# A change to a kernel

A Trainium2 kernel in Tile. Each change is traced through the code before it is run; then its result is given, and at the end why.

## The inputs

From the reference program:

~~~python
kernel_name = 'mk_decoder_preln_d2_seqx_r4_3b2358'
~~~

The reference program's inputs, by name, type and shape:

~~~text
x: float32 [16, 112, 512]
ctx_2048: float32 [16, 375, 512]
mask_BxSx4224_bf0: bool [16, 112, 1056]
L0_attn_weight_qkv: float32 [768, 512]
L0_attn_weight_proj: float32 [512, 512]
L0_xattn_ln_w: float32 [512]
L0_xattn_ln_b: float32 [512]
L0_xattn_wq: float32 [2048, 512]
L0_xattn_wq_scale: float32 []
L0_xattn_q_in_scale: float32 [512]
L0_xattn_wqx: float32 [2048, 512]
L0_xattn_wqx_scale: float32 []
L0_xattn_qx_in_scale: float32 [512]
L0_xattn_wk: float32 [1024, 512]
L0_xattn_wk_scale: float32 []
L0_xattn_k_in_scale: float32 [512]
L0_xattn_wv: float32 [1024, 512]
L0_xattn_wv_scale: float32 []
L0_xattn_v_in_scale: float32 [512]
L0_xattn_w_kv_x: float32 [2048, 512]
L0_xattn_qln_w: float32 [128]
L0_xattn_qln_b: float32 [128]
L0_xattn_kln_w: float32 [128]
L0_xattn_kln_b: float32 [128]
L0_xattn_qxln_w: float32 [128]
L0_xattn_qxln_b: float32 [128]
L0_xattn_kxln_w: float32 [128]
L0_xattn_kxln_b: float32 [128]
L0_xattn_wproj: float32 [512, 4096]
L0_xattn_proj_w_scale: float32 []
L0_xattn_proj_in_scale: float32 []
L0_xattn_proj_smooth: float32 [4096]
L0_ffn_gate_w: float32 [512, 8]
L0_ffn_w1: float32 [8, 512, 448]
L0_ffn_w2: float32 [8, 448, 512]
L0_ffn_w3: float32 [8, 512, 448]
L0_ffn_sw1: float32 [512, 448]
L0_ffn_sw2: float32 [448, 512]
L0_ffn_sw3: float32 [512, 448]
L0_ffn_expert_bias: float32 [8]
L1_attn_Wq: float32 [512, 512]
L1_attn_bq: float32 [512]
L1_attn_Wk: float32 [512, 512]
L1_attn_bk: float32 [512]
L1_attn_Wv: float32 [512, 512]
L1_attn_bv: float32 [512]
L1_attn_Wo: float32 [512, 512]
L1_attn_bo: float32 [512]
L1_xattn_wq: float32 [512, 512]
L1_xattn_wk: float32 [512, 512]
L1_xattn_wv: float32 [512, 512]
L1_xattn_wo: float32 [512, 512]
L1_ffn_W_up: float32 [2048, 512]
L1_ffn_W_gate: float32 [2048, 512]
L1_ffn_W_down: float32 [512, 2048]
~~~

## The kernel

This version passes the check below. Parts that the changes do not touch are left out, as marked.

~~~python
import math
from contextlib import ExitStack
import concourse.bass as bass
import concourse.tile as tile
from concourse import mybir
# ... lines 6 to 11 stand in the diff
AF = mybir.ActivationFunctionType
ALU = mybir.AluOpType
AX = mybir.AxisListType
PSUM = bass.MemoryType.PSUM
DRAM = bass.MemoryType.DRAM
P = 128
B, S, D = 16, 112, 512
SC = 375
CC = 125
NCH = 3
KC = D // P
GB = 4
NB = B // GB
NT = GB * S
E, HID = 8, 448
HC = 112
MW = 2 * KC * HID + 4 * D
MT = (2 * B * S + E * (P - 1)) // P
FQ = 4
SLOTS, SLOT = 4, 6144
NEG = -1.0e30
EPS = 1e-5
ROUND = 1.5 * 2.0**23
FP8_MAX = 448.0
V_LNW, V_LNB, V_INS, V_QLN, V_KLN, V_QXLN, V_KXLN, V_SMOOTH, V_BQ, V_BK, V_END = (
    0, 4, 8, 24, 26, 28, 30, 32, 64, 68, 72,
)
S_WQ, S_WK, S_WV, S_WQX, S_PIN, S_PW, S_END = 0, 1, 2, 3, 4, 5, 6
def bc(ap, shape):
    return ap.to_broadcast(shape)
class Ctx:
    pass
def chunks(slot, at, c, n, rows=P):
    return slot[:rows, at : at + c * n].rearrange("p (c n) -> p c n", c=c)
def row_stats(k, rows, t):
    nc, n = k.nc, len(rows)
    st = k.small.tile([t, n, 6], F32, tag="bn_st", name="bn_st")
    mv = k.small.tile([t, n, 2], F32, tag="bn_mv", name="bn_mv")
    rs = k.small.tile([t, n], F32, tag="bn_rs", name="bn_rs")
    for i, r in enumerate(rows):
        nc.vector.bn_stats(st[:, i, :], r)
        nc.vector.bn_aggr(mv[:, i, :], st[:, i, :])
    nc.scalar.activation(rs, mv[:, :, 1], AF.Sqrt, bias=k.eps[:t])
    nc.vector.reciprocal(rs, rs)
    return mv, rs
def normalize(k, dst, src, mv, rs, i):
    k.nc.vector.tensor_scalar(
        dst, src, mv[:, i, 0:1], rs[:, i : i + 1], ALU.subtract, ALU.mult
    )
def transposed(k, src, t):
    ps = k.psum.tile([P, KC, t], F32, tag="tr", name="ps_xt", bufs=2)
    for c in range(KC):
        k.nc.tensor.transpose(ps[:, c, :], src[:, c * P : (c + 1) * P], k.ident[:t, :t])
    return ps
def block_xt(k, wk, rows, t):
    nc = k.nc
    xt = wk.tile([P, KC, len(rows) * t], F32, tag="xt", name="xt", bufs=2)
    mv, rs = row_stats(k, rows, t)
    for i, r in enumerate(rows):
        xn = wk.tile([t, D], F32, tag="xn", name="xn", bufs=2)
        normalize(k, xn, r, mv, rs, i)
        nc.scalar.copy(xt[:, :, i * t : (i + 1) * t], transposed(k, xn, t))
    return xt
def softmax_rows(k, wk, ps, t, n, kk, scale, mask):
    nc = k.nc
    sc = wk.tile([t, n, kk], F32, tag="sm_s", name="sm_s", bufs=3)
    mx = k.small.tile([t, n], F32, tag="sm_m", name="sm_m")
    sm = k.small.tile([t, n], F32, tag="sm_d", name="sm_d")
    if mask is not None:
        nc.vector.scalar_tensor_tensor(
            sc, ps, scale, bc(mask.unsqueeze(1), [t, n, kk]), ALU.mult, ALU.add
        )
        src, scale = sc, 1.0
    else:
        src = ps
    nc.vector.tensor_reduce(mx, src, AX.X, ALU.max)
    nc.vector.tensor_tensor(sc, src, bc(mx.unsqueeze(2), [t, n, kk]), ALU.subtract)
    nc.scalar.activation(sc, sc, AF.Exp, scale=scale)
    nc.vector.tensor_reduce(sm, sc, AX.X, ALU.add)
    nc.vector.reciprocal(sm, sm)
    nc.gpsimd.tensor_tensor(sc, sc, bc(sm.unsqueeze(2), [t, n, kk]), ALU.mult)
    return sc
def narrow_heads(k, wk, xt, t, ng, qw, q_evac, kw, k_evac, v_of, scale, mask):
    nc, n = k.nc, ng * t
    at = wk.tile([P, KC, GB * t], F32, tag="at", name="at", bufs=2)
    for g in range(KC):
        qp = k.psum.tile([P, 512], F32, tag="mm", name="ps_q", bufs=3)
# ... lines 99 to 102 left out
        qt = wk.tile([P, GB * t], F32, tag="qt", name="qt", bufs=2)
        q_evac(qt[:, :n], qp[:, :n], g)
        kp = k.psum.tile([P, 512], F32, tag="mm", name="ps_k", bufs=3)
# ... lines 106 to 118 left out
            ps = k.psum.tile([t, 4, t], F32, tag="sc", name="ps_s", bufs=2)
            nc.tensor.matmul(ps, qt[:, tok], kd[:, :, tok], start=True, stop=True)
            pr = softmax_rows(k, wk, ps, t, 4, t, scale, mask)
            pt = k.psum.tile([t, 4, t], F32, tag="tr", name="ps_pt", bufs=2)
            for j in range(4):
                nc.tensor.transpose(pt[:, j, :], pr[:, j, :], k.ident[:t, :t])
            ptt = wk.tile([t, 4, t], F32, tag="ptt", name="ptt", bufs=2)
            nc.scalar.copy(ptt, pt)
            av = k.psum.tile([P, t], F32, tag="acc", name="ps_av", bufs=1)
# ... lines 128 to 134 left out
def out_rows(k, at, w, i, t, nk=KC):
    po = k.psum.tile([t, D], F32, tag="mm", name="ps_o", bufs=3)
# ... lines 137 to 147 left out
def stage_attn0(k):
    nc, slot = k.nc, k.slots["attn0", 0]
    wq = chunks(slot, 0, KC, 512)
    wkk = chunks(slot, 2048, KC, 128)
    wv = chunks(slot, 2560, KC, 128)
    wo = chunks(slot, 3072, KC, 512)
    with k.tc.tile_pool(name="s1", bufs=1) as wk:
# ... lines 155 to 171 left out
        rows = [k.x_rows[:, i, :] for i in range(total)]
        for i, row in enumerate(rows):
            nc.scalar.dma_start(out=row, in_=k.a["x_sb"][i * P : (i + 1) * P, :])
        for t0 in range(0, total, GB):
# ... lines 176 to 179 left out
                pv = k.psum.tile([P, P], F32, tag="mm", name="ps_v", bufs=3)
# ... lines 181 to 193 left out
            for i in range(ng):
                po = out_rows(k, at, wo, i, P)
                row = rows[t0 + i]
                nc.vector.tensor_tensor(row, row, po, ALU.add)
                nc.sync.dma_start(
                    out=k.x_dram[(t0 + i) * P : (t0 + i + 1) * P, :], in_=row
                )
    load_next(k)
def load_residual(k):
    rows = k.x_dram.rearrange("(s b) d -> b s d", b=B)
    for b in range(B):
        k.nc.sync.dma_start(out=k.x[:, b, :], in_=rows[b])
def to_fp8(k, y, m, t):
    nc = k.nc
    nc.vector.tensor_scalar(y, y, FP8_MAX, -FP8_MAX, ALU.min, ALU.max)
    nc.vector.tensor_scalar(m.bitcast(U16), y.bitcast(U16), 0x7F80, None, ALU.bitwise_and)
    nc.vector.tensor_scalar(m, m, 2.0**-6, 1.5 * 2.0**20, ALU.max, ALU.mult)
    nc.vector.tensor_tensor(t, y, m, ALU.add)
    nc.vector.tensor_tensor(t, t, m, ALU.subtract)
def head_norm(k, wk, x, t, n):
    nc = k.nc
    mean = k.small.tile([t, n], F32, tag=f"hn_m{n}", name="hn_m")
    var = k.small.tile([t, n], F32, tag=f"hn_v{n}", name="hn_v")
    sq = wk.tile([t, n, P], F32, tag="sq", name="sq", bufs=1)
    nc.vector.tensor_reduce(mean, x, AX.X, ALU.add)
    nc.vector.tensor_scalar(mean, mean, 1.0 / P, None, ALU.mult)
    nc.vector.tensor_tensor(x, x, bc(mean.unsqueeze(2), [t, n, P]), ALU.subtract)
    nc.scalar.activation(sq, x, AF.Square)
    nc.vector.tensor_reduce(var, sq, AX.X, ALU.add)
    nc.scalar.activation(var, var, AF.Sqrt, bias=k.eps[:t], scale=1.0 / P)
    nc.vector.reciprocal(var, var)
    nc.gpsimd.tensor_tensor(x, x, bc(var.unsqueeze(2), [t, n, P]), ALU.mult)
def scaled_shift(k, dst, src, at):
    k.nc.scalar.activation(
        dst, src, AF.Identity, bias=k.vec[:, at + 1 : at + 2], scale=k.vec[:, at : at + 1]
    )
def project_heads(k, wk, av, acc, wp, h0, first, last):
    nc = k.nc
    y = wk.tile([P, 4, S], BF16, tag="cat_y", name="cat_y", bufs=2)
    m = wk.tile([P, 4, S], BF16, tag="cat_m", name="cat_m", bufs=2)
    t = wk.tile([P, 4, S], F32, tag="cat_t", name="cat_t", bufs=2)
    nc.vector.tensor_tensor(
        y, av, bc(k.r_smooth[:, h0 : h0 + 4].unsqueeze(2), [P, 4, S]), ALU.mult
    )
    to_fp8(k, y, m, t)
    for h in range(4):
        nc.tensor.matmul(
            acc, t[:, h, :], wp[:, h, :], start=first and h == 0, stop=last and h == 3
        )
def add_scaled(k, b, acc):
# ... lines 244 to 331 stand in the diff
    nc.vector.tensor_reduce(mx, src, AX.X, ALU.max)
    nc.vector.tensor_scalar(mx, mx, -scale, None, ALU.mult)
    nc.scalar.activation(dst, src, AF.Exp, bias=mx, scale=scale, accum_out=sums)
def stage_fp8_cross(k):
    nc = k.nc
    slots = [k.slots["cross", q] for q in range(4)]
    scale = 1.0 / math.sqrt(P)
    with k.tc.tile_pool(name="s2b", bufs=1) as wk:
        for b in range(B):
            xq = wk.tile([P, KC, S], F32, tag="xq", name="xq", bufs=2)
# ... lines 342 to 344 left out
            acc = k.psum.tile([S, D], F32, tag="acc", name="ps_acc", bufs=1)
# ... lines 346 to 352 left out
                pq = k.psum.tile([S, 512], F32, tag="mm", name="ps_q", bufs=3)
# ... lines 354 to 360 left out
                    pkv = k.psum.tile([CC, 4, P], F32, tag="mm", name="ps_kv", bufs=3)
# ... lines 362 to 370 left out
                qt = wk.tile([P, 4, S], F32, tag="qt", name="qt", bufs=2)
                ps = k.psum.tile([P, 4, S], F32, tag="tr", name="ps_t", bufs=2)
# ... lines 373 to 375 left out
                kt = wk.tile([P, 2, SC], F32, tag="kt", name="kt", bufs=2)
                for g in range(2):
                    ps = k.psum.tile([P, NCH, CC], F32, tag="tr", name="ps_t", bufs=2)
# ... lines 379 to 386 left out
                    ps = k.psum.tile([S, SC], F32, tag="sc", name="ps_s", bufs=2)
                    nc.tensor.matmul(ps, qt[:, h, :], kt[:, h // 2, :], start=True, stop=True)
                    pr = wk.tile([S, SC], F32, tag="pr", name="pr", bufs=6)
# ... lines 390 to 396 left out
                ptt = wk.tile([CC, NCH, 4, S], F32, tag="ptt", name="ptt", bufs=1)
                for ch in range(NCH):
                    pt = k.psum.tile([CC, 4, S], F32, tag="tr", name="ps_pt", bufs=2)
# ... lines 400 to 404 left out
                av = k.psum.tile([P, 4, S], F32, tag="mm", name="ps_av", bufs=3)
# ... lines 406 to 420 left out
    bias = wk.tile([S, E], F32, tag="gbias", name="gbias")
    nc.sync.dma_start(out=bias, in_=k.a["gate_bias"].partition_broadcast(S))
    sh = [S, B, E]
# ... lines 424 to 431 left out
    ps = k.psum.tile(sh, F32, tag="acc", name="ps_g", bufs=1)
# ... lines 433 to 471 left out
    sh = [S, B, E]
# ... lines 473 to 481 left out
    within = k.psum.tile(sh, F32, tag="acc", name="ps_w", bufs=1)
# ... lines 483 to 485 left out
    per_b = k.psum.tile(sh, F32, tag="acc", name="ps_b", bufs=1)
    nc.tensor.matmul(per_b, ones, sel, start=True, stop=True)
    tot = new("g_tot", sh)
# ... lines 489 to 503 left out
    first = new("g_first", [S, E])
    nc.vector.tensor_tensor(first, end, nt, ALU.subtract)
    tiles = new("g_ti", [S, MT])
    nc.gpsimd.iota(
        tiles, pattern=[[1, MT]], base=0, channel_multiplier=0, allow_small_or_imprecise_dtypes=True
# ... lines 509 to 524 left out
    tab = k.psum.tile([P, 2, MT], F32, tag="acc", name="ps_tab", bufs=1)
    slots = []
# ... lines 527 to 537 left out
        slot = new(f"g_slot{i}", [S, B], I32)
        nc.vector.scalar_tensor_tensor(slot, t, float(P), pos, ALU.mult, ALU.add)
        slots.append(slot)
        what = new(f"g_what", [S, B, 2, MT])
        at = what[:, :, 0, :]
# ... lines 543 to 561 left out
    idx, weight = new("g_idx", [P, MT], I32), new("g_w", [P, MT])
# ... lines 563 to 569 left out
def moe_weights(slot):
    return (
        chunks(slot, 0, KC, HID), chunks(slot, KC * HID, KC, HID),
        chunks(slot, 2 * KC * HID, 4, D, HC),
    )
def shared_expert(k, wk, xt, g):
    nc = k.nc
    w1, w3, w2 = moe_weights(k.slots["shared", 0])
    tok = slice(g * NT, (g + 1) * NT)
    hs = []
    for f in range(4):
        cols = slice(f * HC, (f + 1) * HC)
        p1 = k.psum.tile([HC, NT], F32, tag="sc", name="ps_1", bufs=2)
        p3 = k.psum.tile([HC, NT], F32, tag="mm", name="ps_3", bufs=3)
        for pp, w in ((p1, w1), (p3, w3)):
            for c in range(KC):
                nc.tensor.matmul(pp, w[:, c, cols], xt[:, c, tok], start=c == 0, stop=c == 3)
        sl = wk.tile([P, NT], F32, tag="sl", name="sl", bufs=2)
# ... lines 588 to 591 left out
    for i in range(GB):
        b = g * GB + i
        po = k.psum.tile([S, D], F32, tag="mm", name="ps_o", bufs=3)
        for f in range(4):
            nc.tensor.matmul(
# ... lines 597 to 605 stand in the diff
    nc.scalar.copy(xt, transposed(k, xg, P))
    p1 = k.psum.tile([P, HID], F32, tag="sc", name="ps_1", bufs=2)
    p3 = k.psum.tile([P, HID], F32, tag="mm", name="ps_3", bufs=3)
    for pp, w in ((p1, w1), (p3, w3)):
        for c in range(KC):
            nc.tensor.matmul(pp, xt[:, c, :], w[:, c, :], start=c == 0, stop=c == 3)
    gate = weight[:, j : j + 1]
    sl = wk.tile([P, HID], F32, tag="sl", name="sl", bufs=2)
# ... lines 614 to 619 stand in the diff
    ht = wk.tile([HC, 4, P], F32, tag="ht", name="ht", bufs=2)
    nc.vector.tensor_copy(ht, ps)
    po = k.psum.tile([P, D], F32, tag="mm", name="ps_y", bufs=3)
# ... lines 623 to 629 stand in the diff
    with k.tc.tile_pool(name="s3", bufs=1) as wk:
        xt = wk.tile([P, KC, B * S], F32, tag="xts", name="xts")
        for g in range(NB):
            rows = [k.x[:, g * GB + i, :] for i in range(GB)]
            mv, rs = row_stats(k, rows, S)
            for i in range(GB):
                b = g * GB + i
                xn = wk.tile([P, D], F32, tag="row", name="xn", bufs=5)[:S]
# ... lines 638 to 641 left out
        idx, weight, slots, expert = routes(k, wk, hot, gate)
        for g in range(NB // 2):
            shared_expert(k, wk, xt, g)
        k.order = [n for n in range(SLOTS) if n != k.order[k.turn]]
        for j in range(MT):
            e = nc.sync.value_load(expert[:, j : j + 1], min_val=0, max_val=E - 1)
            slot = new_slot(k, "expert")
# ... lines 649 to 671 stand in the diff
        nc.gpsimd.memset(mask, 0.0)
        nc.gpsimd.affine_select(
            out=mask, in_=mask, pattern=[[-1, S]], compare_op=ALU.is_ge, fill=NEG,
            base=0, channel_multiplier=1,
        )
        rows = wk.tile([S, 2, D], F32, tag="rows", name="rows")
        nc.sync.dma_start(out=rows, in_=k.a["attn1_rows"].partition_broadcast(S))
        diagonals(k, wk, NT)
        def q_evac(dst, src, g):
            nc.vector.tensor_scalar(
                dst, src, k.vec[:, V_BQ + g : V_BQ + g + 1], root, ALU.add, ALU.mult
            )
        def k_evac(dst, src, g, j):
# ... lines 685 to 690 stand in the diff
                pv = out_rows(k, xt, wv, i, S)
                nc.vector.tensor_tensor(vn[:, i, :], pv, rows[:, 0, :], ALU.add)
            at = narrow_heads(
                k, wk, xt, S, GB,
# ... lines 695 to 699 left out
            for i in range(GB):
                b = g * GB + i
                po = out_rows(k, at, wo, i, S)
# ... lines 703 to 716 stand in the diff
            kt = wk.tile([P, KC, NT], F32, tag="kt", name="kt")
            for n, (dst, w) in enumerate(((qt, wq), (kt, wkk))):
                for f in range(KC):
                    pp = k.psum.tile([P, NT], F32, tag="mm", name="ps_p", bufs=3)
                    for c in range(KC):
                        nc.tensor.matmul(
                            pp, w[:, c, f * P : (f + 1) * P], xt[:, c, :],
# ... lines 724 to 734 stand in the diff
                nc.sync.dma_start(
                    out=cn, in_=k.a["ctx_2048"][b].rearrange("(a p) d -> p a d", p=CC)
                )
                vn = wk.tile([S, D], F32, tag="vn", name="vn", bufs=2)
                nc.scalar.copy(vn, out_rows(k, xt, wv, i, S))
                ps = k.psum.tile([S, SC + S], F32, tag="sc", name="ps_s", bufs=2)
# ... lines 741 to 748 left out
                pr = wk.tile([S, SC + S], F32, tag="pr", name="pr", bufs=2)
# ... lines 750 to 753 left out
                pt = k.psum.tile([CC, 4, S], F32, tag="tr", name="ps_pt", bufs=2)
# ... lines 755 to 759 left out
                ptt = wk.tile([CC, 4, S], F32, tag="ptt", name="ptt", bufs=2)
# ... lines 761 to 763 left out
                for f in range(KC):
# ... lines 765 to 769 left out
                    nc.tensor.matmul(
                        av[:, f, :], vn[:, cols], ptt[:S, NCH, :], start=False, stop=True
                    )
                at = wk.tile([P, KC, S], F32, tag="at", name="at", bufs=2)
# ... lines 774 to 855 stand in the diff
    at = 0
    for src in parts:
        n = src.shape[1]
        k.nc.sync.dma_start(out=slot[:, at : at + n], in_=src)
        at += n
# ... lines 861 to 871 stand in the diff
    stage_cross1, stage_ffn,
)
@with_exitstack
def program(ctx: ExitStack, tc: tile.TileContext, a, out):
# ... lines 876 to 880 left out
    k.wpool = ctx.enter_context(tc.tile_pool(name="weights", bufs=1))
    k.small = ctx.enter_context(tc.tile_pool(name="small", bufs=3))
    k.psum = ctx.enter_context(tc.tile_pool(name="psum", bufs=1, space=PSUM))
    dram = ctx.enter_context(tc.tile_pool(name="dram", bufs=1, space=DRAM))
# ... lines 885 to 890 stand in the diff
    k.eps = const.tile([P, 1], F32, tag="eps", name="eps")
    nc.gpsimd.memset(k.eps, EPS)
    k.vec = const.tile([P, V_END], F32, tag="vec", name="vec")
    nc.scalar.dma_start(out=k.vec, in_=a["vecs"])
# ... lines 895 to 897 left out
    nc.vector.reciprocal(k.r_ins, k.vec[:, V_INS : V_INS + 16])
    k.r_smooth = const.tile([P, 32], F32, tag="r_smooth", name="r_smooth")
    nc.vector.reciprocal(k.r_smooth, k.vec[:, V_SMOOTH : V_SMOOTH + 32])
    k.c_proj = const.tile([P, 1], F32, tag="c_proj", name="c_proj")
# ... lines 902 to 911 stand in the diff
    import numpy as np
    c = np.ascontiguousarray
    def kxm(w):
        n, kk = w.shape
        return w.T.reshape(kk // P, P, n).transpose(1, 0, 2)
    def pack(*parts):
        return np.concatenate([w.reshape(P, -1) for w in parts], axis=1)
# ... lines 919 to 922 left out
    def four(w, q):
        n = w.shape[0] // 4
        return w[n * q : n * (q + 1)]
# ... lines 926 to 941 left out
    got = {
# ... lines 943 to 947 left out
        "cross_w": np.stack([cross_w(q) for q in range(4)]),
        "ffn_w": np.stack([ffn_w(q) for q in range(FQ)]),
        "vecs": np.concatenate([v.reshape(-1, P).T for v in cols], axis=1),
        "scalars": np.stack([i[f"L0_xattn_{n}"].reshape(()) for n in scalars])[None],
# ... lines 952 to 960 stand in the diff
    w1, w2, w3, sw1, sw2, sw3 = (i[f"L0_ffn_{n}"] for n in ("w1", "w2", "w3", "sw1", "sw2", "sw3"))
    got["L0_ffn_gate_w"] = i["L0_ffn_gate_w"]
    got["shared_w"] = expert_w(sw1, sw3, sw2)[None]
    got["moe_w"] = np.stack([expert_w(w1[e], w3[e], w2[e]) for e in range(E)])
# ... lines 965 to 980 left out
~~~

## The check

Each version is built for the chip and then run in the instruction-level simulator with its race detector on. The run must end, and the outputs must be finite and agree with the reference within bounds. A version can fail by a data race, a semaphore race, a deadlock, NaN or inf, wrong values, a read of memory that it has not written, or a refusal by the build. The simulator fills memory that was never written with NaN and refuses most reads of bytes that still belong to an earlier tile. Tile gives a tile its slot at its first write; tiles of one tag take their slots in the order in which the code first writes them, while other ready work may be reordered; a deadlock over slots is found when the kernel is built. The race detector takes semaphore waits and drains, with what follows from them, as order. Queue order serves between TensorE's matmuls and transposes, except in the row-tile case below; on another engine it does not order a compute instruction's write after an earlier compute instruction's read, whatever the distance. It also counts as data races, when nothing orders them, two engines on one PSUM bank and 32-partition quadrant, reads included; two matmuls from different row tiles of one tiling mode into one bank and quadrant; and two Pool instructions in which different Q7 cores both read or both write the same 16 partitions, the cores being counted from each operand's start partition. A wait on an engine's compute instruction covers its earlier compute instructions. Most reads of SBUF or PSUM bytes last written under another tensor's name are refused, padding included.

## Change 1, to the kernel above

~~~diff
--- before.py
+++ after.py
@@ -6,6 +6,7 @@
 from concourse._compat import with_exitstack
 from concourse.masks import make_identity
 F32 = mybir.dt.float32
+F32R = mybir.dt.float32r
 BF16 = mybir.dt.bfloat16
 U16 = mybir.dt.uint16
 I32 = mybir.dt.int32
@@ -244,88 +245,211 @@
     k.nc.vector.scalar_tensor_tensor(
         k.x[:, b, :], acc, k.c_proj[:S], k.x[:, b, :], ALU.mult, ALU.add
     )
+def rsqrt(k, dst, src, scale, bias):
+    nc, n = k.nc, src.free_size()
+    nc.gpsimd.tensor_scalar(dst, src, scale, bias, ALU.mult, ALU.add)
+    nc.gpsimd.tensor_tensor(
+        dst, dst, bc(k.minus_half[: dst.shape[0]], [dst.shape[0], n]), ALU.pow
+    )
+def round_fp8(k, wk, y, dst, scale=None):
+    nc = k.nc
+    m = wk.tile([P, 4, S], BF16, tag="r8_m", name="r8_m", bufs=2)
+    t = wk.tile([P, 4, S], F32, tag="r8_t", name="r8_t", bufs=2)
+    nc.vector.tensor_scalar(y, y, FP8_MAX, -FP8_MAX, ALU.min, ALU.max)
+    nc.vector.tensor_scalar(m.bitcast(U16), y.bitcast(U16), 0x7F80, None, ALU.bitwise_and)
+    nc.vector.tensor_scalar(m, m, 2.0**-6, 1.5 * 2.0**20, ALU.max, ALU.mult)
+    nc.vector.tensor_tensor(t, y, m, ALU.add)
+    nc.gpsimd.tensor_tensor(dst, t, m, ALU.subtract)
+class SelfWeights:
+    PARTS = ((0, 512, 0), (2048, 256, 4), (3072, 256, 8), (4096, 512, None))
+    def __init__(self, k, q, wk=None):
+        homes = (3, 0) if q % 2 else (1, 2)
+        self.hi, self.lo = (new_slot(k, "self", F32R, n) for n in homes)
+        spare = None if wk else new_slot(k, "raw", F32, 3)
+        for n in range(3):
+            if wk:
+                raw = wk.tile([P, 2048], F32, tag="raw", name="raw", bufs=2)
+            else:
+                raw = spare[:, 2048 * n : 2048 * (n + 1)]
+            k.nc.sync.dma_start(out=raw, in_=k.a["self_w"][q][:, 2048 * n : 2048 * (n + 1)])
+            for at, width, scale in self.PARTS:
+                if at // 2048 == n:
+                    self.part(k, raw[:, at % 2048 : at % 2048 + 4 * width], at, width, scale)
+    def part(self, k, raw, at, width, scale):
+        nc = k.nc
+        w = raw.rearrange("p (c n) -> p c n", c=4)
+        for c in range(4):
+            col = k.c_proj if scale is None else k.w_cols[:, scale + c : scale + c + 1]
+            nc.scalar.activation(w[:, c], w[:, c], AF.Copy, scale=col)
+        if at < 3072:
+            heads = raw.rearrange("p (h d) -> p h d", d=P)
+            n = heads.shape[1]
+            mean = k.small.tile([P, n], F32, tag="w_mean", name="w_mean")
+            nc.vector.tensor_reduce(mean, heads, AX.X, ALU.add)
+            nc.vector.tensor_scalar(mean, mean, 1.0 / P, None, ALU.mult)
+            nc.vector.tensor_tensor(heads, heads, bc(mean.unsqueeze(2), [P, n, P]), ALU.subtract)
+        for c in range(4):
+            cols = slice(at + c * width, at + (c + 1) * width)
+            nc.scalar.copy(self.hi[:, cols], w[:, c])
+            nc.gpsimd.tensor_tensor(
+                self.lo[:, cols], w[:, c], self.hi[:, cols].bitcast(F32), ALU.subtract
+            )
+    def get(self, what):
+        at, width, _ = self.PARTS[what]
+        return [chunks(w, at, 4, width) for w in (self.hi, self.lo)]
+def two_parts(k, out, lhs, w, first=True, last=True):
+    n = w[0].shape[1]
+    for c in range(n):
+        for i in range(2):
+            k.nc.tensor.matmul(
+                out, lhs(c), w[i][:, c, :], start=first and c == 0 and i == 0,
+                stop=last and c == n - 1 and i == 1,
+            )
+def quantize(k, wk, b):
+    nc = k.nc
+    x = k.x[:, b, :]
+    st = k.small.tile([S, 6], F32, tag="qz_st", name="qz_st")
+    mv = k.small.tile([S, 2], F32, tag="qz_mv", name="qz_mv")
+    rs = k.small.tile([S, 1], F32, tag="qz_rs", name="qz_rs")
+    nc.vector.bn_stats(st, x)
+    nc.vector.bn_aggr(mv, st)
+    rsqrt(k, rs, mv[:, 1:2], 1.0 + EPS, EPS * EPS)
+    xn = wk.tile([S, D], F32, tag="xn", name="xn", bufs=2)
+    nc.vector.tensor_scalar(xn, x, mv[:, 0:1], rs, ALU.subtract, ALU.mult)
+    ps = transposed(k, xn, S)
+    xq = wk.tile([P, 3, KC, S], F32R, tag="xq", name="xq", bufs=2)
+    for v in range(4):
+        y = wk.tile([P, 4, S], BF16, tag="r8_y", name="r8_y", bufs=3)
+        for c in range(KC):
+            at = 4 * v + c
+            nc.scalar.activation(
+                y[:, c, :], ps[:, c, :], AF.Identity, bias=k.q_bias[:, at : at + 1],
+                scale=k.q_gain[:, at : at + 1],
+            )
+        if v < 3:
+            round_fp8(k, wk, y, xq[:, v])
+        else:
+            xqx = wk.tile([P, KC, S], F32, tag="xqx", name="xqx", bufs=1)
+            round_fp8(k, wk, y, xqx)
+            cols = k.vec[:, V_INS + 12 : V_INS + 16]
+            nc.gpsimd.tensor_tensor(xqx, xqx, bc(cols.unsqueeze(2), [P, KC, S]), ALU.mult)
+            nc.sync.dma_start(out=k.xqx_dram[b], in_=xqx)
+    nc.sync.dma_start(out=k.xq_dram[b], in_=xq.bitcast(F32))
+    return xq
+class SelfUnit:
+    def __init__(self, k, wk, q, b, w, xq):
+        self.k, self.wk, self.q, self.b, self.w, self.xq = k, wk, q, b, w, xq
+    def project(self):
+        k, wk, nc, xq = self.k, self.wk, self.k.nc, self.xq
+        pq = k.psum.tile([S, 4, P], F32, tag="mm", name="ps_q", bufs=3)
+        two_parts(k, pq, lambda c: xq[:, 0, c, :], self.w.get(0))
+        pkv = k.psum.tile([S, 4, P], F32, tag="mm", name="ps_kv", bufs=3)
+        for i in (1, 2):
+            two_parts(k, pkv[:, 2 * i - 2 : 2 * i, :], lambda c: xq[:, i, c, :], self.w.get(i))
+        self.v = wk.tile([S, 2, P], F32, tag="v", name="v", bufs=4)
+        sq = wk.tile([S, 6, P], F32, tag="sq", name="sq", bufs=1)
+        var = k.small.tile([S, 6], F32, tag="su_v", name="su_v")
+        self.qk = wk.tile([S, 6, P], F32, tag="qk", name="qk", bufs=2)
+        nc.scalar.activation(sq[:, :4], pq, AF.Square)
+        nc.vector.tensor_reduce(var[:, :4], sq[:, :4], AX.X, ALU.add)
+        nc.scalar.activation(sq[:, 4:], pkv[:, :2, :], AF.Square)
+        nc.vector.tensor_reduce(var[:, 4:], sq[:, 4:], AX.X, ALU.add)
+        rsqrt(k, var, var, 1.0 / P, EPS)
+        for at, n, ps in ((0, 4, pq), (4, 2, pkv[:, :2, :])):
+            nc.vector.tensor_tensor(
+                self.qk[:, at : at + n], ps, bc(var[:, at : at + n].unsqueeze(2), [S, n, P]),
+                ALU.mult,
+            )
+        nc.scalar.copy(self.v, pkv[:, 2:, :])
+    def transpose(self):
+        k, wk, nc = self.k, self.wk, self.k.nc
+        self.qt = wk.tile([P, 4, S], F32, tag="qt", name="qt", bufs=2)
+        self.kt = wk.tile([P, 2, S], F32, tag="kt", name="kt", bufs=2)
+        for dst, h0, n, at in ((self.qt, 0, 4, V_QLN), (self.kt, 4, 2, V_KLN)):
+            ps = k.psum.tile([P, n, S], F32, tag="tr", name="ps_t", bufs=2)
+            for h in range(n):
+                nc.tensor.transpose(ps[:, h, :], self.qk[:, h0 + h, :], k.ident[:S, :S])
+            scaled_shift(k, dst, ps, at)
+    def scores(self):
+        k, wk, nc = self.k, self.wk, self.k.nc
+        scale = 1.0 / math.sqrt(P)
+        ps = k.psum.tile([S, 4, S], F32, tag="sc", name="ps_s", bufs=2)
+        for h in range(4):
+            nc.tensor.matmul(
+                ps[:, h, :], self.qt[:, h, :], self.kt[:, h // 2, :], start=True, stop=True
+            )
+        mx = k.small.tile([S, 4], F32, tag="su_m", name="su_m")
+        sums = k.small.tile([S, 4], F32, tag="su_s", name="su_s")
+        self.pr = wk.tile([S, 4, S], F32, tag="pr", name="pr", bufs=3)
+        nc.vector.tensor_reduce(mx, ps, AX.X, ALU.max)
+        nc.vector.tensor_scalar(mx, mx, -scale, None, ALU.mult)
+        for h in range(4):
+            nc.scalar.activation(
+                self.pr[:, h, :], ps[:, h, :], AF.Exp, bias=mx[:, h : h + 1], scale=scale,
+                accum_out=sums[:, h : h + 1],
+            )
+        nc.vector.reciprocal(sums, sums)
+        nc.gpsimd.tensor_tensor(self.pr, self.pr, bc(sums.unsqueeze(2), [S, 4, S]), ALU.mult)
+    def transpose_probs(self):
+        k, wk, nc = self.k, self.wk, self.k.nc
+        ps = k.psum.tile([S, 4, S], F32, tag="tr", name="ps_pt", bufs=2)
+        for h in range(4):
+            nc.tensor.transpose(ps[:, h, :], self.pr[:, h, :], k.ident[:S, :S])
+        self.pt = wk.tile([S, 4, S], F32, tag="pt", name="pt", bufs=2)
+        nc.scalar.copy(self.pt, ps)
+    def values(self):
+        k, wk, nc = self.k, self.wk, self.k.nc
+        av = k.psum.tile([P, 4, S], F32, tag="sc", name="ps_av", bufs=2)
+        for g in range(2):
+            nc.tensor.matmul(
+                av[:, 2 * g : 2 * g + 2, :], self.v[:, g, :], self.pt[:, 2 * g : 2 * g + 2, :],
+                start=True, stop=True,
+            )
+        y = wk.tile([P, 4, S], BF16, tag="r8_y", name="r8_y", bufs=3)
+        smooth = k.r_smooth[:, 4 * self.q : 4 * self.q + 4]
+        nc.vector.tensor_tensor(y, av, bc(smooth.unsqueeze(2), [P, 4, S]), ALU.mult)
+        self.o = wk.tile([P, 4, S], F32R, tag="r8_o", name="r8_o", bufs=2)
+        round_fp8(k, wk, y, self.o)
+    def output(self):
+        k, nc = self.k, self.k.nc
+        acc = k.psum.tile([S, D], F32, tag="acc", name="ps_acc", bufs=1)
+        two_parts(k, acc, lambda h: self.o[:, h, :], self.w.get(3))
+        nc.vector.tensor_tensor(k.x[:, self.b, :], k.x[:, self.b, :], acc, ALU.add)
 def stage_fp8_self(k):
     nc = k.nc
-    slots = [k.slots["self", q] for q in range(4)]
     with k.tc.tile_pool(name="s2a", bufs=1) as wk:
-        for b in range(B):
-            z = k.x[:, b, :]
-            for i in range(2):
-                mv, rs = row_stats(k, [z], S)
-                xn = wk.tile([S, D], F32, tag=f"xn{i}", name=f"xn{i}", bufs=2)
-                normalize(k, xn, z, mv, rs, 0)
-                z = xn
-            ps = transposed(k, z, S)
-            ln = wk.tile([P, KC, S], F32, tag="ln", name="ln", bufs=2)
-            col = lambda at: bc(k.vec[:, at : at + KC].unsqueeze(2), [P, KC, S])
-            nc.vector.tensor_tensor(ln, ps, col(V_LNW), ALU.mult)
-            nc.vector.tensor_tensor(ln, ln, col(V_LNB), ALU.add)
-            sh = [P, 4, KC, S]
-            y = wk.tile(sh, BF16, tag="xq_y", name="xq_y")
-            m = wk.tile(sh, BF16, tag="xq_m", name="xq_m")
-            xq = wk.tile(sh, F32, tag="xq", name="xq", bufs=2)
-            by = lambda v: bc(v.rearrange("p (v c) -> p v c", v=4).unsqueeze(3), sh)
-            nc.vector.tensor_tensor(y, bc(ln.unsqueeze(1), sh), by(k.r_ins), ALU.mult)
-            to_fp8(k, y, m, xq)
-            nc.gpsimd.tensor_tensor(xq, xq, by(k.vec[:, V_INS : V_INS + 16]), ALU.mult)
-            nc.sync.dma_start(out=k.xqx_dram[b], in_=xq[:, 3])
-            acc = k.psum.tile([S, D], F32, tag="acc", name="ps_acc", bufs=1)
-            for q in range(4):
-                wq = chunks(slots[q], 0, KC, 512)
-                wkk = chunks(slots[q], 2048, KC, 256)
-                wv = chunks(slots[q], 3072, KC, 256)
-                wp = chunks(slots[q], 4096, KC, 512)
-                qk = wk.tile([S, 6, P], F32, tag="qk", name="qk", bufs=2)
-                v = wk.tile([S, 2, P], F32, tag="v", name="v", bufs=2)
-                pq = k.psum.tile([S, 512], F32, tag="mm", name="ps_q", bufs=3)
-                for c in range(KC):
-                    nc.tensor.matmul(pq, xq[:, 0, c, :], wq[:, c, :], start=c == 0, stop=c == 3)
-                nc.scalar.activation(
-                    qk[:, 0:4, :], pq.rearrange("p (h d) -> p h d", d=P), AF.Copy,
-                    scale=k.scal[:S, S_WQ : S_WQ + 1],
-                )
-                pkv = k.psum.tile([S, 4, P], F32, tag="mm", name="ps_kv", bufs=3)
-                for at, w in ((0, wkk), (2, wv)):
-                    for c in range(KC):
-                        nc.tensor.matmul(
-                            pkv[:, at : at + 2, :], xq[:, 1 + at // 2, c, :], w[:, c, :],
-                            start=c == 0, stop=c == 3,
-                        )
-                nc.scalar.activation(
-                    qk[:, 4:6, :], pkv[:, 0:2, :], AF.Copy, scale=k.scal[:S, S_WK : S_WK + 1]
-                )
-                nc.scalar.activation(
-                    v, pkv[:, 2:4, :], AF.Copy, scale=k.scal[:S, S_WV : S_WV + 1]
-                )
-                head_norm(k, wk, qk, S, 6)
-                qt = wk.tile([P, 4, S], F32, tag="qt", name="qt", bufs=2)
-                kt = wk.tile([P, 2, S], F32, tag="kt", name="kt", bufs=2)
-                for dst, h0, n, at in ((qt, 0, 4, V_QLN), (kt, 4, 2, V_KLN)):
-                    ps = k.psum.tile([P, n, S], F32, tag="tr", name="ps_t", bufs=2)
-                    for h in range(n):
-                        nc.tensor.transpose(ps[:, h, :], qk[:, h0 + h, :], k.ident[:S, :S])
-                    scaled_shift(k, dst, ps, at)
-                ps = k.psum.tile([S, 4, S], F32, tag="sc", name="ps_s", bufs=2)
-                for h in range(4):
-                    nc.tensor.matmul(
-                        ps[:, h, :], qt[:, h, :], kt[:, h // 2, :], start=True, stop=True
-                    )
-                pr = softmax_rows(k, wk, ps, S, 4, S, 1.0 / math.sqrt(P), None)
-                pt = k.psum.tile([S, 4, S], F32, tag="tr", name="ps_pt", bufs=2)
-                for h in range(4):
-                    nc.tensor.transpose(pt[:, h, :], pr[:, h, :], k.ident[:S, :S])
-                ptt = wk.tile([S, 4, S], F32, tag="ptt", name="ptt", bufs=2)
-                nc.scalar.copy(ptt, pt)
-                av = k.psum.tile([P, 4, S], F32, tag="mm", name="ps_av", bufs=3)
-                for g in range(2):
-                    nc.tensor.matmul(
-                        av[:, 2 * g : 2 * g + 2, :], v[:, g, :], ptt[:, 2 * g : 2 * g + 2, :],
-                        start=True, stop=True,
-                    )
-                project_heads(k, wk, av, acc, wp, 4 * q, q == 0, q == 3)
-                if b == B - 1:
+        units, w = [], k.self_w
+        for n in range(4 * B + 3):
+            q, b = divmod(n, B)
+            at = lambda i: units[n - i] if 0 <= n - i < 4 * B else None
+            if q < 4:
+                if b == 0 and q > 0:
+                    w = k.next_w
+                if q == 0:
+                    xq = quantize(k, wk, b)
+                else:
+                    xq = wk.tile([P, 3, KC, S], F32R, tag="xq", name="xq", bufs=2)
+                    nc.sync.dma_start(out=xq.bitcast(F32), in_=k.xq_dram[b])
+                units.append(SelfUnit(k, wk, q, b, w, xq))
+                units[n].project()
+            if at(1):
+                at(1).scores()
+            if at(2):
+                at(2).transpose_probs()
+            if at(3):
+                at(3).output()
+            if at(2):
+                at(2).values()
+            if at(0):
+                at(0).transpose()
+            if b == 3 and q < 4:
+                if q < 3:
+                    k.next_w = SelfWeights(k, q + 1, wk)
+                if q == 3:
                     load_next(k)
-            add_scaled(k, b, acc)
+                    load_next(k)
+    load_next(k)
+    load_next(k)
 def exp_rows(k, dst, src, scale, sums):
     nc, t = k.nc, dst.shape[0]
     mx = k.small.tile([t, 1], F32, tag="ex_m", name="ex_m", bufs=4)
@@ -597,9 +721,9 @@
                 po, hs[f][:HC, i * S : (i + 1) * S], w2[:, f, :], start=f == 0, stop=f == 3
             )
         nc.vector.tensor_tensor(k.x[:, b, :], k.x[:, b, :], po, ALU.add)
-def expert_tile(k, wk, j, slot, idx, weight):
-    nc = k.nc
-    w1, w3, w2 = moe_weights(slot)
+def expert_up(k, wk, j, slot, idx, weight):
+    nc = k.nc
+    w1, w3, _ = moe_weights(slot)
     xg = wk.tile([P, D], F32, tag="row", name="xg", bufs=5)
     gather(k, xg, k.xn_dram, idx[:, j : j + 1])
     xt = wk.tile([P, KC, P], F32, tag="xgt", name="xgt", bufs=2)
@@ -614,6 +738,10 @@
     h = wk.tile([P, HID], F32, tag="h", name="h", bufs=5)
     nc.scalar.activation(sl, p1, AF.Silu, scale=gate)
     nc.vector.scalar_tensor_tensor(h, p3, gate, sl, ALU.mult, ALU.mult)
+    return h
+def expert_down(k, wk, j, slot, h):
+    nc = k.nc
+    w2 = moe_weights(slot)[2]
     ps = k.psum.tile([HC, 4, P], F32, tag="tr", name="ps_ht", bufs=2)
     for f in range(4):
         nc.tensor.transpose(ps[:, f, :], h[:, f * HC : (f + 1) * HC], k.ident)
@@ -623,7 +751,7 @@
     for f in range(4):
         nc.tensor.matmul(po, ht[:, f, :], w2[:, f, :], start=f == 0, stop=f == 3)
     y = wk.tile([P, D], F32, tag="row", name="y", bufs=5)
-    nc.scalar.copy(y, po)
+    nc.vector.tensor_copy(y, po)
     nc.scalar.dma_start(out=k.y_dram[j * P : (j + 1) * P, :], in_=y)
 def stage_moe(k):
     nc = k.nc
@@ -649,23 +777,30 @@
             nc.sync.dma_start(
                 out=slot[:, : MW], in_=k.a["moe_w"][bass.ds(e, 1)].rearrange("o p n -> (o p) n")
             )
-            expert_tile(k, wk, j, slot, idx, weight)
+            now = (j, slot, expert_up(k, wk, j, slot, idx, weight))
+            if j > 0:
+                expert_down(k, wk, *then)
+            then = now
+        expert_down(k, wk, *then)
         for g in range(NB // 2, NB):
             shared_expert(k, wk, xt, g)
+        k.ternary.homes = [k.order[(k.turn + 1) % 3]]
+        k.ternary.homes += [n for n in range(SLOTS) if n not in k.order]
+        k.ternary.homes += [k.order[(k.turn + 2) % 3], k.order[k.turn]]
         for _ in range(3):
             load_next(k)
-        rest = [k.order[(k.turn + 1 + n) % 3] for n in range(3)]
-        k.order, k.turn = [n for n in range(SLOTS) if n not in rest] + rest, -1
         for b in range(B):
             for slot in slots:
                 y = wk.tile([P, D], F32, tag="row", name="yg", bufs=5)[:S]
                 gather(k, y, k.y_dram, slot[:, b : b + 1])
                 nc.vector.tensor_tensor(k.x[:, b, :], k.x[:, b, :], y, ALU.add)
-        load_next(k)
+def layer1_weights(k, first):
+    return [
+        chunks(k.slots["layer1", n // 3], 2048 * (n % 3), KC, D) for n in range(first, first + 4)
+    ]
 def stage_attn1(k):
     nc = k.nc
-    wq, wkk = (chunks(k.slots["attn1", 0], 2048 * i, KC, D) for i in range(2))
-    wv, wo = (chunks(k.slots["attn1", 1], 2048 * i, KC, D) for i in range(2))
+    wq, wkk, wv, wo = layer1_weights(k, 0)
     root = 1.0 / math.sqrt(math.sqrt(32.0))
     with k.tc.tile_pool(name="s4", bufs=1) as wk:
         mask = wk.tile([S, S], F32, tag="mask", name="mask")
@@ -685,6 +820,7 @@
             bias = k.vec[32 * j : 32 * j + 32, V_BK + g : V_BK + g + 1]
             nc.vector.tensor_scalar(dst, src, bias, root, ALU.add, ALU.mult)
         for g in range(NB):
+            k.ternary.add_up(g)
             xt = block_xt(k, wk, [k.x[:, g * GB + i, :] for i in range(GB)], S)
             vn = wk.tile([S, GB, D], F32, tag="vn", name="vn")
             for i in range(GB):
@@ -703,14 +839,13 @@
                 ob = wk.tile([S, D], F32, tag="ob", name="ob", bufs=2)
                 nc.vector.tensor_tensor(ob, po, rows[:, 1, :], ALU.add)
                 nc.gpsimd.tensor_tensor(k.x[:, b, :], k.x[:, b, :], ob, ALU.add)
-    load_next(k)
-    load_next(k)
 def stage_cross1(k):
     nc = k.nc
-    wq, wkk = (chunks(k.slots["cross1", 0], 2048 * i, KC, D) for i in range(2))
-    wv, wo = (chunks(k.slots["cross1", 1], 2048 * i, KC, D) for i in range(2))
+    wq, wkk, wv, wo = layer1_weights(k, 4)
     scale = 1.0 / math.sqrt(D)
     with k.tc.tile_pool(name="s5", bufs=1) as wk:
+        k.ternary.scales(wk)
+        todo = [(q, m) for q in (0, 1) for m in range(3)]
         for g in range(NB):
             xt = block_xt(k, wk, [k.x[:, g * GB + i, :] for i in range(GB)], S)
             qt = wk.tile([P, KC, NT], F32, tag="qt", name="qt")
@@ -724,11 +859,11 @@
                             start=c == 0, stop=c == 3,
                         )
                     (nc.vector.tensor_copy if n else nc.scalar.copy)(dst[:, f, :], pp)
-            if g == NB - 1:
-                load_next(k)
             for i in range(GB):
                 b = g * GB + i
                 tok = slice(i * S, (i + 1) * S)
+                if todo and b % 2:
+                    k.ternary.load(wk, *todo.pop(0), k.slots["layer1", 2][:, 4096:])
                 ct = wk.tile([P, KC, SC], F32, tag="ct", name="ct", bufs=2)
                 nc.sync.dma_start(out=ct, in_=k.a["ctx_t"][b])
                 cn = wk.tile([CC, NCH, D], F32, tag="cn", name="cn", bufs=2)
@@ -774,82 +909,119 @@
                 nc.scalar.copy(at, av)
                 po = out_rows(k, at, wo, 0, S)
                 nc.vector.tensor_tensor(k.x[:, b, :], k.x[:, b, :], po, ALU.add)
-    load_next(k)
-def stage_ffn(k):
-    nc = k.nc
-    slots = [k.slots["ffn", q] for q in range(FQ)]
-    with k.tc.tile_pool(name="s6", bufs=1) as wk:
-        sums = wk.tile([P, 3, FQ], F32, tag="sums", name="sums")
-        for q in range(FQ):
-            nc.vector.tensor_reduce(
-                sums[:, :, q], slots[q].rearrange("p (m n) -> p m n", m=3), AX.X, ALU.add,
-                apply_absolute_value=True,
-            )
-        tot = wk.tile([P, 3], F32, tag="tot", name="tot")
-        nc.vector.tensor_reduce(tot, sums, AX.X, ALU.add)
+class Ternary:
+    def __init__(self, k, pool):
+        self.k, self.slots = k, {}
+        self.sums = pool.tile([P, 3, FQ], F32, tag="t_sums", name="t_sums")
+        self.s = pool.tile([P, 3], F32, tag="t_s", name="t_s")
+        self.half = pool.tile([P, 2, 3], F32, tag="t_half", name="t_half")
+    def part(self, q, m):
+        return self.k.a["ffn_w"][q][:, 2048 * m : 2048 * (m + 1)]
+    def add_up(self, q):
+        nc = self.k.nc
+        slot = new_slot(self.k, "sum", F32, self.homes[1])
+        for m in range(3):
+            w = slot[:, 2048 * m : 2048 * (m + 1)]
+            nc.sync.dma_start(out=w, in_=self.part(q, m))
+            nc.scalar.activation(w, w, AF.Abs, accum_out=self.sums[:, m, q : q + 1])
+    def scales(self, wk):
+        nc = self.k.nc
+        tot = wk.tile([P, 3], F32, tag="t_tot", name="t_tot")
+        nc.vector.tensor_reduce(tot, self.sums, AX.X, ALU.add)
         ones = wk.tile([P, P], F32, tag="ones", name="ones")
         nc.gpsimd.memset(ones, 1.0)
-        pt = k.psum.tile([P, 3], F32, tag="acc", name="ps_tot", bufs=1)
+        pt = self.k.psum.tile([P, 3], F32, tag="acc", name="ps_tot", bufs=1)
         nc.tensor.matmul(pt, ones, tot, start=True, stop=True)
-        sc = wk.tile([P, 3], F32, tag="scale", name="scale")
-        rc = wk.tile([P, 3], F32, tag="rscale", name="rscale")
-        nc.vector.tensor_scalar(sc, pt, 1.0 / (4 * D * D), 1e-8, ALU.mult, ALU.add)
-        nc.vector.reciprocal(rc, sc)
-        def ternary(q, m):
-            w = slots[q][:, 2048 * m : 2048 * (m + 1)]
-            t = wk.tile([P, 2048], F32, tag="tern", name="tern", bufs=2)
-            nc.vector.tensor_scalar(t, w, rc[:, m : m + 1], ROUND, ALU.mult, ALU.add)
-            nc.vector.tensor_scalar(t, t, ROUND, 1.0, ALU.subtract, ALU.min)
-            nc.vector.tensor_scalar(t, t, -1.0, sc[:, m : m + 1], ALU.max, ALU.mult)
-            nc.gpsimd.tensor_tensor(t, t, w, ALU.subtract)
-            nc.gpsimd.tensor_tensor(w, w, t, ALU.add)
+        nc.vector.tensor_scalar(self.s, pt, 1.0 / (4 * D * D), 1e-8, ALU.mult, ALU.add)
+        for i, f in enumerate((0.5, -0.5)):
+            nc.vector.tensor_scalar(self.half[:, i], self.s, f, None, ALU.mult)
+    def load(self, wk, q, m, w):
+        nc = self.k.nc
+        if m == 0:
+            self.slots[q] = new_slot(self.k, "ffn", F32R, self.homes[q])
+        nc.sync.dma_start(out=w, in_=self.part(q, m))
+        neg = wk.tile([P, 2048], BF16, tag="neg", name="neg", bufs=1)
+        nc.vector.tensor_scalar(neg, w, self.half[:, 1, m : m + 1], None, ALU.is_lt)
+        nc.vector.scalar_tensor_tensor(
+            self.slots[q][:, 2048 * m : 2048 * (m + 1)], w, self.half[:, 0, m : m + 1], neg,
+            ALU.is_gt, ALU.subtract,
+        )
+def halves(k, hi, lo, x):
+    k.nc.scalar.copy(hi, x)
+    k.nc.vector.tensor_tensor(lo, x, hi.bitcast(F32), ALU.subtract)
+def stage_ffn(k):
+    nc, t = k.nc, k.ternary
+    with k.tc.tile_pool(name="s6", bufs=1) as wk:
+        todo = [(q, m) for q in (2, 3) for m in range(3)]
         for g in range(NB):
-            xt = block_xt(k, wk, [k.x[:, g * GB + i, :] for i in range(GB)], S)
-            hs = []
-            for q in range(FQ):
-                if g == 0:
-                    ternary(q, 0)
-                    ternary(q, 1)
-                wu = chunks(slots[q], 0, KC, 512)
-                wg = chunks(slots[q], 2048, KC, 512)
-                h = wk.tile([P, 4, NT], F32, tag="h", name="h", bufs=5)
-                for f in range(4):
-                    cols = slice(f * P, (f + 1) * P)
-                    pu = k.psum.tile([P, NT], F32, tag="sc", name="ps_u", bufs=2)
-                    pg = k.psum.tile([P, NT], F32, tag="tr", name="ps_g", bufs=2)
-                    for pp, w in ((pu, wu), (pg, wg)):
-                        for c in range(KC):
+            rows = [k.x[:, g * GB + i, :] for i in range(GB)]
+            xt = wk.tile([P, 2, KC, NT], F32R, tag="xt", name="xt", bufs=2)
+            mv, rs = row_stats(k, rows, S)
+            for i, r in enumerate(rows):
+                xn = wk.tile([S, D], F32, tag="xn", name="xn", bufs=2)
+                normalize(k, xn, r, mv, rs, i)
+                ps = k.psum.tile([P, KC, S], F32, tag="sc", name="ps_xt", bufs=2)
+                for c in range(KC):
+                    nc.tensor.transpose(ps[:, c, :], xn[:, c * P : (c + 1) * P], k.ident[:S, :S])
+                tok = slice(i * S, (i + 1) * S)
+                halves(k, xt[:, 0, :, tok], xt[:, 1, :, tok], ps)
+            out = [
+                k.psum.tile([S, D], F32, tag="mm" if i < 3 else "acc", name="ps_o", bufs=3 if i < 3 else 1)
+                for i in range(GB)
+            ]
+            def down(n, h):
+                q, f = divmod(n, 4)
+                wd = chunks(t.slots[q], 4096, 4, D)
+                for i in range(GB):
+                    for part in range(2):
+                        nc.tensor.matmul(
+                            out[i], h[:, part, i * S : (i + 1) * S], wd[:, f, :],
+                            start=n == 0 and part == 0, stop=n == 4 * FQ - 1 and part == 1,
+                        )
+            for n in range(4 * FQ):
+                q, f = divmod(n, 4)
+                if todo and f == 0:
+                    for m in range(3):
+                        w = wk.tile([P, 2048], F32, tag="tern", name="tern", bufs=2)
+                        t.load(wk, *todo.pop(0), w)
+                cols = slice(f * P, (f + 1) * P)
+                pu = k.psum.tile([P, NT], F32, tag="sc", name="ps_u", bufs=2)
+                pg = k.psum.tile([P, NT], F32, tag="tr", name="ps_g", bufs=2)
+                for m, pp in enumerate((pu, pg)):
+                    w = chunks(t.slots[q], 2048 * m, KC, 512)
+                    for c in range(KC):
+                        for part in range(2):
                             nc.tensor.matmul(
-                                pp, w[:, c, cols], xt[:, c, :], start=c == 0, stop=c == 3
+                                pp, w[:, c, cols], xt[:, part, c, :],
+                                start=c == 0 and part == 0, stop=c == 3 and part == 1,
                             )
-                    sl = wk.tile([P, NT], F32, tag="sl", name="sl", bufs=2)
-                    nc.scalar.activation(sl, pu, AF.Silu)
-                    nc.vector.tensor_tensor(h[:, f, :], sl, pg, ALU.mult)
-                hs.append(h)
-            if g == 0:
-                for q in range(FQ):
-                    ternary(q, 2)
+                sl = wk.tile([P, NT], F32, tag="sl", name="sl", bufs=2)
+                nc.scalar.activation(sl, pu, AF.Silu, scale=t.s[:, 0:1])
+                hf = wk.tile([P, NT], F32, tag="hf", name="hf", bufs=2)
+                nc.vector.scalar_tensor_tensor(hf, pg, t.s[:, 1:2], sl, ALU.mult, ALU.mult)
+                h = wk.tile([P, 2, NT], F32R, tag="h", name="h", bufs=3)
+                halves(k, h[:, 0], h[:, 1], hf)
+                if n > 0:
+                    down(n - 1, then)
+                then = h
+            down(n, then)
             for i in range(GB):
                 b = g * GB + i
-                po = k.psum.tile([S, D], F32, tag="mm", name="ps_o", bufs=3)
-                for q in range(FQ):
-                    wd = chunks(slots[q], 4096, 4, D)
-                    for f in range(4):
-                        nc.tensor.matmul(
-                            po, hs[q][:, f, i * S : (i + 1) * S], wd[:, f, :],
-                            start=q == 0 and f == 0, stop=q == FQ - 1 and f == 3,
-                        )
                 xo = wk.tile([S, D], F32, tag="xo", name="xo", bufs=2)
-                nc.vector.tensor_tensor(xo, po, k.x[:, b, :], ALU.add)
+                nc.vector.scalar_tensor_tensor(
+                    xo, out[i], t.s[:S, 2:3], k.x[:, b, :], ALU.mult, ALU.add
+                )
                 nc.sync.dma_start(out=k.out[b], in_=xo)
-def new_slot(k, what):
-    k.turn = (k.turn + 1) % len(k.order)
-    return k.wpool.tile([P, SLOT], F32, tag=f"slot{k.order[k.turn]}", name=f"w_{what}")
+def new_slot(k, what, dt=F32, n=None):
+    if n is None:
+        k.turn = (k.turn + 1) % len(k.order)
+        n = k.order[k.turn]
+    return k.wpool.tile([P, SLOT], dt, tag=f"slot{n}", name=f"w_{what}")
 def load_next(k):
     if not k.loads:
         return
     what, i = k.loads.pop(0)
-    w = k.a[f"{what}_w"][i]
+    w = k.a["layer1_2_w"] if (what, i) == ("layer1", 2) else k.a[f"{what}_w"][i]
     n = w.shape[-1]
     parts = [w[:, at : min(at + 2048, n)] for at in range(0, n, 2048)]
     slot = new_slot(k, what)
@@ -861,11 +1033,9 @@
     k.slots[what, i] = slot
 LOADS = (
     [("attn0", 0)]
-    + [("self", q) for q in range(4)]
     + [("cross", q) for q in range(4)]
     + [("shared", 0)]
-    + [(what, i) for what in ("attn1", "cross1") for i in range(2)]
-    + [("ffn", q) for q in range(FQ)]
+    + [("layer1", i) for i in range(3)]
 )
 STAGES = (
     stage_attn0, load_residual, stage_fp8_self, stage_fp8_cross, stage_moe, stage_attn1,
@@ -885,6 +1055,7 @@
     k.x_dram = dram.tile([B * S, D], F32, tag="x_dram", name="x_dram")
     k.xn_dram = dram.tile([B * S, D], F32, tag="xn_dram", name="xn_dram")
     k.y_dram = dram.tile([MT * P, D], F32, tag="y_dram", name="y_dram")
+    k.xq_dram = dram.tile([B, P, 3, KC, S], F32, tag="xq_dram", name="xq_dram")
     k.xqx_dram = dram.tile([B, P, KC, S], F32, tag="xqx_dram", name="xqx_dram")
     k.ident = const.tile([P, P], F32, tag="ident", name="ident")
     make_identity(nc, k.ident)
@@ -902,10 +1073,24 @@
     nc.vector.tensor_tensor(
         k.c_proj, k.scal[:, S_PIN : S_PIN + 1], k.scal[:, S_PW : S_PW + 1], ALU.mult
     )
+    k.ternary = Ternary(k, const)
     k.x_rows = const.tile([P, B, D], F32, tag="x", name="x")
     k.x = k.x_rows[:S]
-    for _ in range(SLOTS):
-        load_next(k)
+    k.minus_half = const.tile([P, 1], F32, tag="mhalf", name="mhalf")
+    nc.gpsimd.memset(k.minus_half, -0.5)
+    k.q_gain, k.q_bias, k.w_cols = (
+        const.tile([P, 16], F32, tag=n, name=n) for n in ("q_gain", "q_bias", "w_cols")
+    )
+    four = lambda v: v.rearrange("p (v c) -> p v c", v=4)
+    for dst, at in ((k.q_gain, V_LNW), (k.q_bias, V_LNB)):
+        row = bc(k.vec[:, at : at + KC].unsqueeze(1), [P, 4, KC])
+        nc.vector.tensor_tensor(four(dst), four(k.r_ins), row, ALU.mult)
+    nc.vector.tensor_tensor(
+        four(k.w_cols), four(k.vec[:, V_INS : V_INS + 16]),
+        bc(k.scal[:, S_WQ : S_WQ + 4].unsqueeze(2), [P, 4, KC]), ALU.mult,
+    )
+    load_next(k)
+    k.self_w = SelfWeights(k, 0)
     for stage in STAGES:
         stage(k)
 def laid_out(i):
@@ -952,9 +1137,10 @@
         "gate_bias": i["L0_ffn_expert_bias"][None],
         "attn1_rows": np.stack([i["L1_attn_bv"], i["L1_attn_bo"]])[None],
     }
-    for what, names in (("attn1", "Wq Wk Wv Wo"), ("cross1", "wq wk wv wo")):
-        w = [kxm(i[f"L1_{what.replace('cross', 'xattn')[:-1]}_{n}"]) for n in names.split()]
-        got[f"{what}_w"] = np.stack([pack(*w[:2]), pack(*w[2:])])
+    names = [f"attn_W{n}" for n in "qkvo"] + [f"xattn_w{n}" for n in "qkvo"]
+    w = [kxm(i[f"L1_{n}"]) for n in names]
+    got["layer1_w"] = np.stack([pack(*w[3 * n : 3 * n + 3]) for n in range(2)])
+    got["layer1_2_w"] = pack(*w[6:])
     def expert_w(w1, w3, w2):
         w2 = np.pad(w2.reshape(4, HC, D).transpose(1, 0, 2), ((0, P - HC), (0, 0), (0, 0)))
         return pack(kxm(w1.T), kxm(w3.T), w2)
~~~

### Trace

1. The diff, hunk by hunk.
 - F32R is added as a name.
 - `rsqrt`, `round_fp8`, `SelfWeights`, `two_parts`, `quantize` and `SelfUnit` are added. `stage_fp8_self` becomes q-outer over 64 units. Among the tags touched are mm, tr, sc, acc, r8_*, xq, and weight slots 0 to 3 through explicit homes. The loads at its end change.
 - The expert tile splits into `expert_up` and `expert_down`; the copy of y moves to VectorE.
 - The MoE stage defers the down half by one trip, sets `k.ternary.homes`, and loses its last load.
 - attn1 and cross1 take weights from `layer1` slots and lose their own loads; `Ternary` is added.
 - `stage_ffn` is rewritten with hi/lo halves; mm and acc hold four output tiles.
 - `new_slot` takes a dtype and an explicit slot; `load_next` special-cases layer1 2.
 - `LOADS` loses self, attn1, cross1 and ffn, and gains three layer1 entries.
 - `program` adds xq_dram and constants, and replaces four loads by one plus `SelfWeights(k, 0)`. `laid_out` packs layer1.

2. PSUM banks. The tags are mm 3, tr 2, sc 2, acc 1, which is 8 banks of 2 KiB. Could `stage_ffn` exhaust them? `out` takes mm three times and acc once; pu and the transposes use sc, pg uses tr. Nothing else in the group uses mm or acc, so nothing in the group asks for a fifth output bank. `ps_xt` is 4*112*4 = 1792 bytes, inside one bank. It closes.

3. Zero regions in `project`. pkv holds i=1 in columns 0..255 and i=2 in 256..511 of one bank. The second group's `start` clears the bits of the whole bank, but the first group has already issued its last matmul by then, and the Trainium skill's PSUM page says that data is left in place. It closes.

4. `rsqrt` in `quantize`. Two layer norms in a row give 1/sqrt(v+e) times 1/sqrt(v/(v+e)+e), that is 1/sqrt(v(1+e)+e*e). The call passes `1.0 + EPS, EPS * EPS`, which matches. Both operands are SBUF tiles, so GpSimd may read them. It closes.

5. Do the self projections keep the scales that were removed? `w_cols` at 0, 4, 8 holds V_INS group 0, 1, 2 times scalars S_WQ, S_WK, S_WV, applied per row in `part`. The last part is scaled by `c_proj`, so `output` adds without a scale. The column mean is removed from q and k weights (`at < 3072`), which replaces the mean subtraction. It closes.

6. Pipeline order in `stage_fp8_self`. At n=0 only unit 0 projects and transposes. At n=3, unit 2 gives scores, unit 1 transposes probabilities, unit 0 outputs, unit 1 computes values, unit 3 transposes. At n=66 only unit 63 outputs. `v` has four buffers and `r8_o` two, enough for these distances. For q>0, `xq_dram[b]` was written in the q=0 pass. It closes.

7. Loads, counted by hand. `LOADS` now holds attn0, cross 0..3, shared, layer1 0..2: nine entries. `program` takes attn0. The line at the end of `stage_attn0`, `    load_next(k)`, is untouched by the diff, so it pops the next entry. Before the change that was self 3; now it is cross 0. The self stage then makes two loads at q=3, b=3 and two after the pool, four in all: cross 1, 2, 3 and shared. Four loads there alone would be the four cross entries. The extra one is a question about slots.

8. Which slot does cross 0 take? `new_slot` without n advances `k.turn` through `k.order`. The lines that initialise these are left out, so all cases are taken. Writers per weight tag, each tag with one buffer, in code order:
 - `SelfWeights(k, 0)`: hi in slot 1, lo in slot 2, raw in slot 3.
 - end of `stage_attn0`: cross 0 in some slot X.
 - n=3: `SelfWeights(k, 1, wk)`: hi in slot 3, lo in slot 0.
 - n=19: `SelfWeights(k, 2, wk)`: hi in slot 1, lo in slot 2.
 - n=35: `SelfWeights(k, 3, wk)`: hi in slot 3, lo in slot 0.
 With the order 0, 1, 2, 3, attn0 sits in slot 0 and X is 1. Whatever X is, a later self tile is first written in it after cross 0: self 1 or self 2.

9. Can the cross 0 DMA slip behind the self tile? Its first write is the `dma_start` inside `load_next`, called in `stage_attn0`. Tiles of one tag are first written in code order, so self 2 hi in slot 1 must wait until cross 0 is released.

10. When is cross 0 released? A tile is released after all its accessors. `stage_fp8_cross` takes `k.slots["cross", q]` for q in 0..3 and works over b from 0 to 15. Could those reads run early, before the self stage ends? Their tiles share PSUM tags with it: `pq` of cross is a later writer of mm, and `acc` a later writer of the single acc buffer. Every mm tile of self units 32..63 is first written before any mm tile of the cross stage. Those units' `two_parts` read `self.w` of q=2, which is the tile that waits.

11. The cycle, with X=1: self 2 hi waits for the release of cross 0; that release waits for the cross stage's matmuls; those wait for mm slots behind unit 32's `pq`; unit 32's `pq` needs self 2 hi. With X=2 the same holds through self 2 lo; with X=3 or 0 through self 1 and unit 16. No line breaks it, since the unit order and the slot order are both fixed by code.

12. The same extra pop disturbs later stages. The old count was four in `program`, one in attn0, four in self, three plus one in MoE, two in attn1, two in cross1: 17 of 18, so one load, shared, stands in left-out lines. Here that load would take layer1 0, and `k.order[k.turn]` in MoE would no longer name the shared slot. This comes later than step 11.

13. Remaining places. `expert_down(k, wk, *then)` runs one trip behind: `now` holds slot j while slot j-1 is live, and three slots are in the rotation. `Ternary.add_up` writes `sums` for q 0..3 before `scales` reads them. No earlier fault appears in them.

14. Weighing. The slot cycle of step 11 holds for every starting order and every schedule, and slots are assigned when the kernel is built, so it would be met before any value is computed. The misplaced loads of step 12 rank after it. The forecast is a deadlock over the weight slots, found by the build.

Verdict before the run: it deadlocks (chance of passing: 4 in 100).

### Result

The version deadlocked.

~~~text
DeadlockException: Deadlock detected!
Tile raw_5280 (needed by I-5281, InstDMACopy from kernel.py::274) is waiting for a slot of tag 'raw' (without tag= or offset=, a tile's tag is its name) of pool 's2a' (bufs=2); all of that tag's slots are held by raw_5232, raw_5250.
Tile w_self_5230 (needed by I-5242, InstTensorCopy from kernel.py::293) is waiting for a slot of tag 'slot1' of pool 'weights' (bufs=1); all of that tag's slots are held by w_cross_2209.
Tile xq_6680 (needed by I-6681, InstDMACopy from kernel.py::432) is waiting for a slot of tag 'xq' (without tag= or offset=, a tile's tag is its name) of pool 's2a' (bufs=2); all of that tag's slots are held by xq_6482, xq_6581.
If the tiles on a line above must be live at the same time, raise bufs= for their tag or give some of them another tag.
  line 1163, in kernel: with tile.TileContext(nc) as tc:
~~~

## Trying a fix

Steps 7 to 11 found it: `w_cross_2209` is cross 0, popped by the untouched `load_next(k)` ending `stage_attn0`, and holds `slot1`; `w_self_5230` is self 2's hi part. The `raw` and `xq` lines queue behind. The self stage's four loads already suffice, so the early one must go.

~~~diff
--- before.py
+++ after.py
@@ -200,5 +200,4 @@
                     out=k.x_dram[(t0 + i) * P : (t0 + i + 1) * P, :], in_=row
                 )
-    load_next(k)
 def load_residual(k):
     rows = k.x_dram.rearrange("(s b) d -> b s d", b=B)
~~~

With the early load gone, cross 0 and 1 take slots 1 and 2 after self 2's last output, and cross 2 and 3 take slots 3 and 0. One left-out load, likely shared, and three in MoE make nine in all, so the computed `homes` line up with the layer1 slots. Remaining risk lies in faults the build never reached: races or values in the rewritten stages. None shows in the printed code. Chance of passing: 88 in 100.

The patched version passed the check.

The patched version passes the check; it was not run on a chip. It cures the fault by removing the cause, adds no order and keeps the new stages whole. It gives up only the early fetch of cross 0, which now starts in the self stage's q=3 pass. The forecast's total of nine rests on a guess at left-out lines for one load, and its slots for cross 1 to 3 rest on the starting order, which is also left out. No other printed place needs mending.

## Why change 1 failed

The deciding rule is the builder's, given under the check: tiles of one tag are first written in code order. In this kernel each weight tag has one buffer. A tile can never give way if one of its readers itself waits, through data or through another slot, for the next tile of its slot. Before the change every weight tile took its slot through `k.order`, with no explicit homes to collide with a fetched one.

On a chip. The build stops while the instructions are being ordered, so no program exists and nothing reaches a chip.

The trace in hindsight. The forecast was right. Steps 7 to 11 decided it: the leftover load in 7, and the cycle in 11. The message settles the open question of X in step 8: it is slot 1.

Step 10 is false in part: after naming units 32..63 it says "Those units' `two_parts` read `self.w` of q=2". Only units 32..47 use q=2; units 48..63 use q=3. Step 11 needs only unit 32, so the cycle stands.

Step 12 rests on left-out lines for one load; its 17 of 18 recounts correctly. The misplaced load it describes is absent from the patched version, which no longer makes the extra pop.

To carry over. When a change takes entries out of a shared load list and gives some tiles fixed slots, recount every remaining load call, even in unchanged stages, and check that no reader of a loaded tile waits, through data or through another slot, for the next tile of its slot.
